# A change to a kernel

A Trainium2 kernel in raw Bass. Each change is traced through the code before it is run; then its result is given, and at the end why.

## The inputs

From the reference program:

~~~python
kernel_name = 'mk_adaln_ffn_d1_seqx_r4_237bf5'
_drawn_inputs = setup_inputs
def setup_inputs(seed: int=0):
    np.random.seed(seed)
    _w = jnp.asarray
    def _rec_inputs():
        import jax
        import jax.numpy as jnp
        _rk = jax.random.key(seed)
        x = -7.109e-05 + 0.9999 * jax.random.normal(jax.random.fold_in(_rk, 1), (128, 64, 1024), jnp.float32)
        _lenS = 64 - jax.random.randint(jax.random.fold_in(_rk, 7), (128,), 0, max(1, 64 // 4) + 1, jnp.int32)
        _lenS2 = 64 - jax.random.randint(jax.random.fold_in(_rk, 8), (128,), 0, max(1, 64 // 4) + 1, jnp.int32)
        itok_B_0_15 = jax.random.randint(jax.random.fold_in(_rk, 11), (128,), 0, 16, jnp.int32)
        return (x, itok_B_0_15)
    x, itok_B_0_15 = _rec_inputs()
    def _L0_cond_setup():
        import jax, jax.numpy as jnp
        import numpy as np
        B, C, T = (64, 64, 1024)
        S, D = (16, 64)
        key = jax.random.key(seed)
        k1, k2, k3 = jax.random.split(key, 3)
        x = jax.random.normal(k1, (B, C, T), dtype=jnp.float32)
        condition = jax.random.randint(k2, (B,), 0, S, dtype=jnp.int64)
        bound = float(np.sqrt(6.0 / C))
        weights = jax.random.uniform(k3, (S, C, D), dtype=jnp.float32, minval=-bound, maxval=bound)
        return {'x': x, 'condition': condition, 'weights': weights}
    _L0_cond_all = _L0_cond_setup()
    _L0_cond_in = {k: v for k, v in _L0_cond_all.items() if k in ('weights',)}
    del _L0_cond_all
    def _L0_ffn_setup():
        import jax, jax.numpy as jnp
        import numpy as np
        B, S, IN, OUT = (4, 512, 1024, 1024)
        key = jax.random.key(seed)
        k_x, k_w, k_s, k_b = jax.random.split(key, 4)
        x = jax.random.normal(k_x, (B, S, IN), dtype=jnp.float16)
        w_q = jax.random.randint(k_w, (IN, OUT), -128, 128, dtype=jnp.int32).astype(jnp.int8)
        scale = (jax.random.uniform(k_s, (OUT,), dtype=jnp.float32) * 0.02 + 0.001).astype(jnp.float16)
        bias = jax.random.normal(k_b, (OUT,), dtype=jnp.float16)
        return {'x': x, 'w_q': w_q, 'scale': scale, 'bias': bias}
    _L0_ffn_all = _L0_ffn_setup()
    _L0_ffn_in = {k: v for k, v in _L0_ffn_all.items() if k in ('w_q', 'scale', 'bias')}
    del _L0_ffn_all
    return {'x': x, 'itok_B_0_15': itok_B_0_15, 'L0_cond_weights': _L0_cond_in['weights'], 'L0_ffn_w_q': _L0_ffn_in['w_q'], 'L0_ffn_scale': _L0_ffn_in['scale'], 'L0_ffn_bias': _L0_ffn_in['bias']}
def setup_inputs(seed=0):
    import zlib
    import numpy as np
    out = dict(_drawn_inputs(seed))
    spreads = {}
    factors = {}
    for name, (base, spread) in spreads.items():
        noise = np.random.default_rng([zlib.crc32(name.encode()), seed]).standard_normal(out[name].shape)
        drawn = base * np.exp(spread * noise) if base else spread * noise
        out[name] = jnp.asarray(drawn.astype(out[name].dtype))
    for name, factor in factors.items():
        out[name] = (out[name] * factor).astype(out[name].dtype)
    return out
~~~

## The kernel

This version passes the check below.

~~~python
import concourse.bass as bass
from concourse import mybir
from contextlib import ExitStack
def cond_ffn_residual(
    nc: bass.Bass,
    x: bass.AP,
    cond: bass.AP,
    cond_w: bass.AP,
    w_q_words: bass.AP,
    scale: bass.AP,
    bias: bass.AP,
    out: bass.AP,
):
    fp32 = mybir.dt.float32
    fp32r = mybir.dt.float32r
    fp16 = mybir.dt.float16
    int8 = mybir.dt.int8
    int32 = mybir.dt.int32
    ALU = mybir.AluOpType
    ACT = mybir.ActivationFunctionType
    P = 128
    B, C, T = x.shape
    S, _, D = cond_w.shape
    O = bias.shape[0]
    BP = P // C
    PAIRS = B // BP
    KT = T // P
    NH = 512
    HALVES = O // NH
    SLOTS = 4
    ROUNDS = PAIRS // SLOTS
    YS = 2
    DMA = 16
    x_pairs = x.rearrange("(n b) c t -> n (b c) t", b=BP)
    out_pairs = out.rearrange("(n b) d o -> n (b d) o", b=BP)
    cond_w_rows = cond_w.rearrange("s c d -> (s c) d")
    ctx = ExitStack()
    with ctx:
        def sb(name, shape, dt):
            return ctx.enter_context(nc.sbuf_tensor(name, shape, dt))
        def pb(name, shape, dt):
            return ctx.enter_context(nc.psum_tensor(name, shape, dt))
        def sem(name):
            return ctx.enter_context(nc.semaphore(name))
        cond_sb = sb("cond_sb", [1, B], int32)
        wq_words = sb("wq_words", [P, KT, O // 4], int32)
        wq_sb = wq_words[:, :, :].bitcast(int8)
        wq16 = sb("wq16", [P, KT, O], fp16)
        w16 = sb("w16", [P, KT, O], fp16)
        w = sb("w", [P, KT, O], fp32r)
        scale_bc = sb("scale_bc", [P, O], fp16)
        bias_bc = sb("bias_bc", [P, O], fp16)
        xs = [sb(f"xs{s}", [P, T], fp32) for s in range(SLOTS)]
        cw = [sb(f"cw{s}", [P, D], fp32) for s in range(SLOTS)]
        res = [sb(f"res{s}", [P, O], fp32) for s in range(SLOTS)]
        y_hi = [sb(f"y_hi{s}", [P, KT, BP, D], fp32r) for s in range(YS)]
        y_lo = [sb(f"y_lo{s}", [P, KT, BP, D], fp32r) for s in range(YS)]
        y_ps = [pb(f"y_ps{b}", [P, KT, D], fp32) for b in range(BP)]
        z_ps = [[pb(f"z_ps{s}_{h}", [P, NH], fp32) for h in range(HALVES)] for s in range(YS)]
        s_cond = sem("cond_loaded")
        s_scale = sem("scale_loaded")
        s_bias = sem("bias_loaded")
        s_wq = [sem(f"wq_loaded{k}") for k in range(KT)]
        s_wq16 = sem("wq16_ready")
        s_w16 = sem("w16_ready")
        s_w = sem("w_ready")
        s_x = [sem(f"x_loaded{s}") for s in range(SLOTS)]
        s_cw = [sem(f"cw_loaded{s}") for s in range(SLOTS)]
        s_y = sem("y_done")
        s_yhi = sem("y_hi_ready")
        s_ylo = sem("y_lo_ready")
        s_z = sem("z_half_done")
        s_xb = sem("x_plus_bias_ready")
        s_res = sem("result_half_ready")
        s_out = [sem(f"out_stored{s}") for s in range(SLOTS)]
        block = ctx.enter_context(nc.Block())
        def rounds(eng, body):
            body(0, True, False)
            with eng.Fori(1, ROUNDS - 1) as r:
                body(r, False, False)
            body(ROUNDS - 1, False, True)
        @block.sync
        def _(sp):
            sp.dma_start(cond_sb[:, :], cond.rearrange("(a b) -> a b", a=1)).then_inc(s_cond, DMA)
            def load(pair, s):
                sp.dma_start(xs[s][:, :], x_pairs[bass.ds(pair, 1), :, :].rearrange("a p t -> (a p) t")
                             ).then_inc(s_x[s], DMA)
                for b in range(BP):
                    c = sp.value_load(cond_sb[0:1, bass.ds(pair * BP + b, 1)], min_val=0, max_val=S - 1)
                    sp.dma_start(cw[s][b * C:(b + 1) * C, :],
                                 cond_w_rows[bass.ds(c * C, C), :]).then_inc(s_cw[s], DMA)
            sp.dma_start(xs[0][:, :], x_pairs[0, :, :]).then_inc(s_x[0], DMA)
            sp.wait_ge(s_cond, DMA)
            for b in range(BP):
                c = sp.value_load(cond_sb[0:1, b:b + 1], min_val=0, max_val=S - 1)
                sp.dma_start(cw[0][b * C:(b + 1) * C, :],
                             cond_w_rows[bass.ds(c * C, C), :]).then_inc(s_cw[0], DMA)
            for s in range(1, SLOTS):
                load(s, s)
            def body(r, first, last):
                for s in range(SLOTS):
                    pair = r * SLOTS + s
                    if not last:
                        sp.wait_ge(s_y, pair + 1)
                        sp.wait_ge(s_xb, pair + 1)
                        load(pair + SLOTS, s)
                    sp.wait_ge(s_res, HALVES * (pair + 1))
                    sp.dma_start(out_pairs[bass.ds(pair, 1), :, :].rearrange("a p o -> (a p) o"),
                                 res[s][:, :]).then_inc(s_out[s], DMA)
            rounds(sp, body)
            for s in range(SLOTS):
                sp.wait_ge(s_out[s], DMA * ROUNDS)
        @block.gpsimd
        def _(pool):
            pool.wait_ge(s_bias, DMA)
            def body(r, first, last):
                for s in range(SLOTS):
                    pair = r * SLOTS + s
                    pool.wait_ge(s_x[s], DMA * (r + 1))
                    if not first:
                        pool.wait_ge(s_out[s], DMA * r)
                    nc.gpsimd.tensor_tensor(res[s][:, :], xs[s][:, :], bias_bc[:, :], ALU.add
                                            ).then_inc(s_xb, 1)
            rounds(pool, body)
        @block.scalar
        def _(act):
            act.dma_start(scale_bc[:, :], scale.rearrange("(a o) -> a o", a=1).to_broadcast([P, O])
                          ).then_inc(s_scale, DMA)
            for k in range(KT):
                act.dma_start(wq_words[:, k, :], w_q_words[k * P:(k + 1) * P, :]).then_inc(s_wq[k], DMA)
            act.dma_start(bias_bc[:, :], bias.rearrange("(a o) -> a o", a=1).to_broadcast([P, O])
                          ).then_inc(s_bias, DMA)
            for k in range(KT):
                act.wait_ge(s_wq[k], DMA)
                nc.scalar.activation(wq16[:, k, :], wq_sb[:, k, :], ACT.Copy).then_inc(s_wq16, 1)
            def body(r, first, last):
                for s in range(SLOTS):
                    pair = r * SLOTS + s
                    act.wait_ge(s_y, pair + 1)
                    if not first or s >= YS:
                        act.wait_ge(s_z, HALVES * (pair - YS + 1))
                    for b in range(BP):
                        nc.scalar.activation(y_hi[s % YS][:, :, b, :], y_ps[b][:, :, :], ACT.Copy
                                             ).then_inc(s_yhi, 1)
            rounds(act, body)
        @block.vector
        def _(dve):
            dve.wait_ge(s_scale, DMA)
            for k in range(KT):
                dve.wait_ge(s_wq16, k + 1)
                nc.vector.tensor_tensor(w16[:, k, :], wq16[:, k, :], scale_bc[:, :], ALU.mult
                                        ).then_inc(s_w16, 1)
                dve.wait_ge(s_w16, k + 1)
                nc.vector.tensor_copy(w[:, k, :], w16[:, k, :]).then_inc(s_w, 1)
            def split(pair, s, first):
                if not (first and s < YS):
                    dve.wait_ge(s_z, HALVES * (pair - YS + 1))
                for b in range(BP):
                    dve.wait_ge(s_yhi, BP * pair + b + 1)
                    nc.vector.tensor_tensor(y_lo[s % YS][:, :, b, :], y_ps[b][:, :, :],
                                            y_hi[s % YS][:, :, b, :].bitcast(fp32), ALU.subtract
                                            ).then_inc(s_ylo, 1)
            split(0, 0, True)
            def body(r, first, last):
                for s in range(SLOTS):
                    pair = r * SLOTS + s
                    if not (last and s == SLOTS - 1):
                        split(pair + 1, (s + 1) % SLOTS, first and s < SLOTS - 1)
                    dve.wait_ge(s_xb, pair + 1)
                    for h in range(HALVES):
                        dve.wait_ge(s_z, HALVES * pair + h + 1)
                        nc.vector.tensor_tensor(res[s][:, h * NH:(h + 1) * NH], z_ps[s % YS][h][:, :],
                                                res[s][:, h * NH:(h + 1) * NH], ALU.add
                                                ).then_inc(s_res, 1)
            rounds(dve, body)
        @block.tensor
        def _(pe):
            def stage1(pair, s, r, first):
                pe.wait_ge(s_x[s], DMA * (r + 1))
                pe.wait_ge(s_cw[s], BP * DMA * (r + 1))
                if not first:
                    pe.wait_ge(s_ylo, BP * pair)
                for k in range(KT):
                    for b in range(BP):
                        c = slice(b * C, (b + 1) * C)
                        last = nc.tensor.matmul(y_ps[b][:, k, :], xs[s][c, k * P:(k + 1) * P], cw[s][c, :],
                                                start=True, stop=True)
                last.then_inc(s_y, 1)
            def stage2(pair, s, first, first_pair):
                pe.wait_ge(s_yhi, BP * (pair + 1))
                pe.wait_ge(s_ylo, BP * (pair + 1))
                if not (first and s < YS):
                    pe.wait_ge(s_res, HALVES * (pair - YS + 1))
                for h in range(HALVES):
                    for k in range(KT):
                        if first_pair and h == 0:
                            pe.wait_ge(s_w, k + 1)
                        for part in (y_hi,):
                            last = nc.tensor.matmul(z_ps[s % YS][h][:, :],
                                                    part[s % YS][:, k, :, :].rearrange("p b d -> p (b d)"),
                                                    w[:, k, h * NH:(h + 1) * NH],
                                                    start=(k == 0 and part is y_hi),
                                                    stop=(k == KT - 1))
                    last.then_inc(s_z, 1)
            stage1(0, 0, 0, True)
            def body(r, first, last):
                for s in range(SLOTS):
                    pair = r * SLOTS + s
                    if not (last and s == SLOTS - 1):
                        stage1(pair + 1, (s + 1) % SLOTS, r + (s + 1) // SLOTS, False)
                    stage2(pair, s, first, first and s == 0)
            rounds(pe, body)
_INS = ['x', 'itok_B_0_15', 'L0_cond_weights', 'L0_ffn_w_q', 'L0_ffn_scale', 'L0_ffn_bias']
_OUTS = [((128, 64, 1024), 'float32')]
def kernel(**inputs):
    import numpy as _np
    import concourse.bacc as _bacc
    from concourse import mybir as _mybir
    from concourse.bass_utils import run_bass_kernel_spmd as _run
    nc = _bacc.Bacc("TRN2", target_bir_lowering=False, num_devices=1)
    arrays, args = {}, []
    for name in _INS:
        a = _np.ascontiguousarray(inputs[name])
        if a.dtype == _np.int8:
            a = a.view(_np.int32)
        arrays[f"in_{name}_dram"] = a
        args.append(nc.dram_tensor(f"in_{name}_dram", a.shape, _mybir.dt.from_np(a.dtype), kind="ExternalInput").ap())
    for i, (shape, dtype) in enumerate(_OUTS):
        dt = _mybir.dt.from_np(_np.dtype(dtype))
        args.append(nc.dram_tensor(f"out_{i}_dram", shape, dt, kind="ExternalOutput").ap())
    cond_ffn_residual(nc, *args)
    r = _run(nc, [arrays], core_ids=[0])
    got = tuple(r.results[0][f"out_{i}_dram"] for i in range(len(_OUTS)))
    return got[0]
~~~

## The check

Each version is built for the chip and then run in the instruction-level simulator with its race detector on. The run must end, and the outputs must be finite and agree with the reference within bounds. A version can fail by a data race, a semaphore race, a deadlock, NaN or inf, wrong values, a read of memory that it has not written, or a refusal by the build. The simulator fills memory that was never written with NaN and refuses most reads of bytes that still belong to an earlier tile.

## Change 1, to the kernel above

~~~diff
--- before.py
+++ after.py
@@ -19,21 +19,39 @@
     ALU = mybir.AluOpType
     ACT = mybir.ActivationFunctionType
     P = 128
+    Q = 32
+    NQ = P // Q
     B, C, T = x.shape
-    S, _, D = cond_w.shape
+    _, S, D = cond_w.shape
     O = bias.shape[0]
     BP = P // C
     PAIRS = B // BP
     KT = T // P
+    TQ = T // NQ
     NH = 512
     HALVES = O // NH
     SLOTS = 4
     ROUNDS = PAIRS // SLOTS
-    YS = 2
+    TWO = 2
+    GP = HALVES * BP
     DMA = 16
+    WG = 2
+    WARM = 16
+    ACT_WIDENS = [1, 4]
+    ACT_LAG = 2
+    DVE_WIDENS = [k for k in range(KT) if k not in ACT_WIDENS]
     x_pairs = x.rearrange("(n b) c t -> n (b c) t", b=BP)
     out_pairs = out.rearrange("(n b) d o -> n (b d) o", b=BP)
-    cond_w_rows = cond_w.rearrange("s c d -> (s c) d")
+    wq_tiles = w_q_words.rearrange("(g k t) o -> k g t o", g=NQ, t=Q)
+    def rows(b):
+        return slice(b * C, (b + 1) * C)
+    def cols(h):
+        return slice(h * NH, (h + 1) * NH)
+    def exists(pair):
+        return 0 <= pair < PAIRS if isinstance(pair, int) else True
+    def at_least(eng, semaphore, value):
+        if not isinstance(value, int) or value > 0:
+            eng.wait_ge(semaphore, value)
     ctx = ExitStack()
     with ctx:
         def sb(name, shape, dt):
@@ -43,6 +61,8 @@
         def sem(name):
             return ctx.enter_context(nc.semaphore(name))
         cond_sb = sb("cond_sb", [1, B], int32)
+        table = sb("table", [P, S, D], fp32)
+        parts = sb("parts", [P, S, 3 * D], fp32r)
         wq_words = sb("wq_words", [P, KT, O // 4], int32)
         wq_sb = wq_words[:, :, :].bitcast(int8)
         wq16 = sb("wq16", [P, KT, O], fp16)
@@ -50,166 +70,259 @@
         w = sb("w", [P, KT, O], fp32r)
         scale_bc = sb("scale_bc", [P, O], fp16)
         bias_bc = sb("bias_bc", [P, O], fp16)
-        xs = [sb(f"xs{s}", [P, T], fp32) for s in range(SLOTS)]
-        cw = [sb(f"cw{s}", [P, D], fp32) for s in range(SLOTS)]
+        table_load = sb("table_load", [P, 1], fp32)
+        idle = sb("idle", [P, NH], fp16)
+        xq = [sb(f"xq{s}", [P, NQ, TQ], fp32) for s in range(SLOTS)]
+        xt = [sb(f"xt{s}", [P, KT, P], fp32) for s in range(TWO)]
+        xt_hi = [sb(f"xt_hi{s}", [P, KT, P], fp32r) for s in range(TWO)]
+        xt_lo = [sb(f"xt_lo{s}", [P, KT, P], fp32r) for s in range(TWO)]
+        gg = [[sb(f"gg{s}_{b}", [P, O], fp32r) for b in range(BP)] for s in range(TWO)]
+        cw = [[sb(f"cw{s}_{b}", [P, 2 * D], fp32r) for b in range(BP)] for s in range(TWO)]
+        low = sb("low", [P, O], fp32)
+        both = [sb(f"both{s}", [P, O], fp32) for s in range(TWO)]
         res = [sb(f"res{s}", [P, O], fp32) for s in range(SLOTS)]
-        y_hi = [sb(f"y_hi{s}", [P, KT, BP, D], fp32r) for s in range(YS)]
-        y_lo = [sb(f"y_lo{s}", [P, KT, BP, D], fp32r) for s in range(YS)]
-        y_ps = [pb(f"y_ps{b}", [P, KT, D], fp32) for b in range(BP)]
-        z_ps = [[pb(f"z_ps{s}_{h}", [P, NH], fp32) for h in range(HALVES)] for s in range(YS)]
+        g_ps = [pb(f"g_ps{h}", [P, NH], fp32) for h in range(HALVES)]
+        o_ps = [pb(f"o_ps{b}", [P, O], fp32) for b in range(BP)]
         s_cond = sem("cond_loaded")
+        s_table = sem("table_loaded")
         s_scale = sem("scale_loaded")
         s_bias = sem("bias_loaded")
-        s_wq = [sem(f"wq_loaded{k}") for k in range(KT)]
+        s_wq = [sem(f"wq_loaded{g}") for g in range(KT // WG)]
         s_wq16 = sem("wq16_ready")
         s_w16 = sem("w16_ready")
-        s_w = sem("w_ready")
+        s_w_act = sem("w_by_act_ready")
+        s_w_dve = sem("w_by_dve_ready")
+        s_idle = sem("idle_zeroed")
+        s_thi = sem("table_high_ready")
+        s_tlo = sem("table_low_ready")
+        s_xq = [sem(f"xq_loaded{s}") for s in range(SLOTS)]
         s_x = [sem(f"x_loaded{s}") for s in range(SLOTS)]
-        s_cw = [sem(f"cw_loaded{s}") for s in range(SLOTS)]
-        s_y = sem("y_done")
-        s_yhi = sem("y_hi_ready")
-        s_ylo = sem("y_lo_ready")
-        s_z = sem("z_half_done")
+        s_xt = sem("xt_ready")
+        s_xthi = sem("xt_hi_ready")
+        s_xtlo = sem("xt_lo_ready")
+        s_g = sem("g_half_done")
+        s_ghi = sem("g_hi_ready")
+        s_glo = sem("g_lo_ready")
+        s_cw = sem("cw_ready")
+        s_o = sem("o_batch_done")
+        s_low = sem("low_ready")
+        s_both = sem("both_ready")
         s_xb = sem("x_plus_bias_ready")
-        s_res = sem("result_half_ready")
+        s_res = sem("result_ready")
         s_out = [sem(f"out_stored{s}") for s in range(SLOTS)]
         block = ctx.enter_context(nc.Block())
-        def rounds(eng, body):
-            body(0, True, False)
+        def rounds(eng, period, extra):
+            def one(r):
+                for s in range(SLOTS):
+                    period(r * SLOTS + s, s, r)
+            one(0)
             with eng.Fori(1, ROUNDS - 1) as r:
-                body(r, False, False)
-            body(ROUNDS - 1, False, True)
+                one(r)
+            one(ROUNDS - 1)
+            for s in range(extra):
+                period(PAIRS + s, s, ROUNDS)
         @block.sync
         def _(sp):
+            def pair_of(ap, pair):
+                return ap[pair, :, :] if isinstance(pair, int) else (
+                    ap[bass.ds(pair, 1), :, :].rearrange("a p t -> (a p) t"))
+            def load_quarters(pair, s):
+                for q in range(NQ):
+                    sp.dma_start(xq[s][:, q, :],
+                                 pair_of(x_pairs, pair)[q * Q:(q + 1) * Q, :].rearrange("c (g t) -> g c t", g=NQ)
+                                 ).then_inc(s_xq[s], DMA)
+            def load_x(pair, s):
+                sp.dma_start(res[s][:, :], pair_of(x_pairs, pair)).then_inc(s_x[s], DMA)
+            def load_wq(k):
+                sp.dma_start(wq_words[:, k, :], wq_tiles[k, :, :, :]).then_inc(s_wq[k // WG], DMA)
+            sp.dma_start(scale_bc[:, :], scale.rearrange("(a o) -> a o", a=1).to_broadcast([P, O])
+                         ).then_inc(s_scale, DMA)
+            for k in range(WG):
+                load_wq(k)
+            load_quarters(0, 0)
+            for k in range(WG, KT):
+                load_wq(k)
+            load_quarters(1, 1)
             sp.dma_start(cond_sb[:, :], cond.rearrange("(a b) -> a b", a=1)).then_inc(s_cond, DMA)
-            def load(pair, s):
-                sp.dma_start(xs[s][:, :], x_pairs[bass.ds(pair, 1), :, :].rearrange("a p t -> (a p) t")
-                             ).then_inc(s_x[s], DMA)
-                for b in range(BP):
-                    c = sp.value_load(cond_sb[0:1, bass.ds(pair * BP + b, 1)], min_val=0, max_val=S - 1)
-                    sp.dma_start(cw[s][b * C:(b + 1) * C, :],
-                                 cond_w_rows[bass.ds(c * C, C), :]).then_inc(s_cw[s], DMA)
-            sp.dma_start(xs[0][:, :], x_pairs[0, :, :]).then_inc(s_x[0], DMA)
-            sp.wait_ge(s_cond, DMA)
             for b in range(BP):
-                c = sp.value_load(cond_sb[0:1, b:b + 1], min_val=0, max_val=S - 1)
-                sp.dma_start(cw[0][b * C:(b + 1) * C, :],
-                             cond_w_rows[bass.ds(c * C, C), :]).then_inc(s_cw[0], DMA)
-            for s in range(1, SLOTS):
-                load(s, s)
-            def body(r, first, last):
-                for s in range(SLOTS):
-                    pair = r * SLOTS + s
-                    if not last:
-                        sp.wait_ge(s_y, pair + 1)
-                        sp.wait_ge(s_xb, pair + 1)
-                        load(pair + SLOTS, s)
-                    sp.wait_ge(s_res, HALVES * (pair + 1))
-                    sp.dma_start(out_pairs[bass.ds(pair, 1), :, :].rearrange("a p o -> (a p) o"),
-                                 res[s][:, :]).then_inc(s_out[s], DMA)
-            rounds(sp, body)
+                sp.dma_start(table[rows(b), :, :], cond_w).then_inc(s_table, DMA)
+            sp.dma_start(bias_bc[:, :], bias.rearrange("(a o) -> a o", a=1).to_broadcast([P, O])
+                         ).then_inc(s_bias, DMA)
+            load_x(0, 0)
+            for s in range(2, SLOTS):
+                load_quarters(s, s)
+            def period(pair, s, r):
+                if exists(pair + SLOTS):
+                    sp.wait_ge(s_xt, pair + 1)
+                    load_quarters(pair + SLOTS, s)
+                if exists(pair + 1):
+                    t = (s + 1) % SLOTS
+                    at_least(sp, s_out[t], DMA * (r + (s + 1) // SLOTS))
+                    load_x(pair + 1, t)
+                if exists(pair - 2):
+                    t = (s - 2) % SLOTS
+                    sp.wait_ge(s_res, pair - 1)
+                    sp.dma_start(pair_of(out_pairs, pair - 2), res[t][:, :]).then_inc(s_out[t], DMA)
+            rounds(sp, period, 2)
             for s in range(SLOTS):
                 sp.wait_ge(s_out[s], DMA * ROUNDS)
         @block.gpsimd
         def _(pool):
-            pool.wait_ge(s_bias, DMA)
-            def body(r, first, last):
-                for s in range(SLOTS):
-                    pair = r * SLOTS + s
+            def take_low(pair, two):
+                pool.wait_ge(s_xt, pair + 1)
+                pool.wait_ge(s_xthi, pair + 1)
+                nc.gpsimd.tensor_tensor(xt_lo[two][:, :, :], xt[two][:, :, :], xt_hi[two][:, :, :].bitcast(fp32),
+                                        ALU.subtract).then_inc(s_xtlo, 1)
+            take_low(0, 0)
+            def period(pair, s, r):
+                if exists(pair - 2):
+                    t = (s - 2) % SLOTS
+                    pool.wait_ge(s_xb, pair - 1)
+                    pool.wait_ge(s_both, BP * (pair - 1))
+                    nc.gpsimd.tensor_tensor(res[t][:, :], res[t][:, :], both[s % TWO][:, :], ALU.add
+                                            ).then_inc(s_res, 1)
+                if exists(pair + 1):
+                    at_least(pool, s_g, HALVES * pair)
+                    take_low(pair + 1, (s + 1) % TWO)
+                if exists(pair):
+                    if isinstance(pair, int) and pair == 0:
+                        pool.wait_ge(s_bias, DMA)
                     pool.wait_ge(s_x[s], DMA * (r + 1))
-                    if not first:
-                        pool.wait_ge(s_out[s], DMA * r)
-                    nc.gpsimd.tensor_tensor(res[s][:, :], xs[s][:, :], bias_bc[:, :], ALU.add
+                    nc.gpsimd.tensor_tensor(res[s][:, :], res[s][:, :], bias_bc[:, :], ALU.add
                                             ).then_inc(s_xb, 1)
-            rounds(pool, body)
+            rounds(pool, period, 2)
         @block.scalar
         def _(act):
-            act.dma_start(scale_bc[:, :], scale.rearrange("(a o) -> a o", a=1).to_broadcast([P, O])
-                          ).then_inc(s_scale, DMA)
+            def take_high(pair, two):
+                act.wait_ge(s_xt, pair + 1)
+                nc.scalar.activation(xt_hi[two][:, :, :], xt[two][:, :, :], ACT.Copy).then_inc(s_xthi, 1)
+            def pick(pair, two):
+                for b in range(BP):
+                    c = act.value_load(cond_sb[0:1, bass.ds(pair * BP + b, 1)], min_val=0, max_val=S - 1)
+                    nc.scalar.activation(cw[two][b][:, :],
+                                         parts[:, bass.ds(c, 1), b * D:(b + 2) * D].bitcast(fp32)
+                                         .rearrange("p a d -> p (a d)"), ACT.Copy).then_inc(s_cw, 1)
+            def g_high(pair, two, h):
+                act.wait_ge(s_g, HALVES * pair + h + 1)
+                for b in range(BP):
+                    nc.scalar.activation(gg[two][b][rows(b), cols(h)], g_ps[h][rows(b), :], ACT.Copy
+                                         ).then_inc(s_ghi, 1)
+            act.wait_ge(s_idle, 1)
+            nc.scalar.activation(table_load[:, :], idle[:, 0:1], ACT.Copy)
             for k in range(KT):
-                act.dma_start(wq_words[:, k, :], w_q_words[k * P:(k + 1) * P, :]).then_inc(s_wq[k], DMA)
-            act.dma_start(bias_bc[:, :], bias.rearrange("(a o) -> a o", a=1).to_broadcast([P, O])
-                          ).then_inc(s_bias, DMA)
-            for k in range(KT):
-                act.wait_ge(s_wq[k], DMA)
+                act.wait_ge(s_wq[k // WG], DMA * WG)
                 nc.scalar.activation(wq16[:, k, :], wq_sb[:, k, :], ACT.Copy).then_inc(s_wq16, 1)
-            def body(r, first, last):
-                for s in range(SLOTS):
-                    pair = r * SLOTS + s
-                    act.wait_ge(s_y, pair + 1)
-                    if not first or s >= YS:
-                        act.wait_ge(s_z, HALVES * (pair - YS + 1))
+                if k - ACT_LAG in ACT_WIDENS:
+                    act.wait_ge(s_w16, k - ACT_LAG + 1)
+                    nc.scalar.activation(w[:, k - ACT_LAG, :], w16[:, k - ACT_LAG, :], ACT.Copy).then_inc(s_w_act, 1)
+                if k == 1:
+                    take_high(0, 0)
+            act.wait_ge(s_table, BP * DMA)
+            for at in (0, 2 * D):
+                nc.scalar.activation(parts[:, :, at:at + D], table[:, :, :], ACT.Copy).then_inc(s_thi, 1)
+            act.wait_ge(s_cond, DMA)
+            def period(pair, s, r):
+                if exists(pair - 1):
+                    g_high(pair - 1, (s - 1) % TWO, 1)
+                if exists(pair + 1):
+                    at_least(act, s_g, HALVES * pair)
+                    take_high(pair + 1, (s + 1) % TWO)
+                if exists(pair):
+                    at_least(act, s_o, BP * (pair - 1))
+                    if isinstance(pair, int) and pair == 0:
+                        act.wait_ge(s_tlo, 1)
+                        act.wait_ge(s_thi, 2)
+                    pick(pair, s % TWO)
+                    g_high(pair, s % TWO, 0)
+                if exists(pair - 1):
                     for b in range(BP):
-                        nc.scalar.activation(y_hi[s % YS][:, :, b, :], y_ps[b][:, :, :], ACT.Copy
-                                             ).then_inc(s_yhi, 1)
-            rounds(act, body)
+                        act.wait_ge(s_o, BP * (pair - 1) + b + 1)
+                        at_least(act, s_both, BP * (pair - 2) + b + 1)
+                        nc.scalar.activation(low[rows(b), :], o_ps[b][rows(1 - b), :], ACT.Copy
+                                             ).then_inc(s_low, 1)
+            rounds(act, period, 1)
         @block.vector
         def _(dve):
+            nc.vector.memset(idle[:, :], 0.0).then_inc(s_idle, 1)
+            def transpose(pair, s, r, two):
+                dve.wait_ge(s_xq[s], DMA * NQ * (r + 1))
+                nc.vector.transpose(xt[two][:, :, :].rearrange("p j (q c) -> p q j c", c=Q),
+                                    xq[s][:, :, :].rearrange("p q (j t) -> p q j t", t=Q)).then_inc(s_xt, 1)
+            def g_low(pair, two, h):
+                for b in range(BP):
+                    dve.wait_ge(s_ghi, GP * pair + BP * h + b + 1)
+                    nc.vector.tensor_tensor(gg[two][b][rows(1 - b), cols(h)], g_ps[h][rows(b), :],
+                                            gg[two][b][rows(b), cols(h)].bitcast(fp32), ALU.subtract
+                                            ).then_inc(s_glo, 1)
             dve.wait_ge(s_scale, DMA)
             for k in range(KT):
                 dve.wait_ge(s_wq16, k + 1)
                 nc.vector.tensor_tensor(w16[:, k, :], wq16[:, k, :], scale_bc[:, :], ALU.mult
                                         ).then_inc(s_w16, 1)
-                dve.wait_ge(s_w16, k + 1)
-                nc.vector.tensor_copy(w[:, k, :], w16[:, k, :]).then_inc(s_w, 1)
-            def split(pair, s, first):
-                if not (first and s < YS):
-                    dve.wait_ge(s_z, HALVES * (pair - YS + 1))
-                for b in range(BP):
-                    dve.wait_ge(s_yhi, BP * pair + b + 1)
-                    nc.vector.tensor_tensor(y_lo[s % YS][:, :, b, :], y_ps[b][:, :, :],
-                                            y_hi[s % YS][:, :, b, :].bitcast(fp32), ALU.subtract
-                                            ).then_inc(s_ylo, 1)
-            split(0, 0, True)
-            def body(r, first, last):
-                for s in range(SLOTS):
-                    pair = r * SLOTS + s
-                    if not (last and s == SLOTS - 1):
-                        split(pair + 1, (s + 1) % SLOTS, first and s < SLOTS - 1)
-                    dve.wait_ge(s_xb, pair + 1)
-                    for h in range(HALVES):
-                        dve.wait_ge(s_z, HALVES * pair + h + 1)
-                        nc.vector.tensor_tensor(res[s][:, h * NH:(h + 1) * NH], z_ps[s % YS][h][:, :],
-                                                res[s][:, h * NH:(h + 1) * NH], ALU.add
-                                                ).then_inc(s_res, 1)
-            rounds(dve, body)
+                if k in DVE_WIDENS:
+                    dve.wait_ge(s_w16, k + 1)
+                    nc.vector.tensor_copy(w[:, k, :], w16[:, k, :]).then_inc(s_w_dve, 1)
+                if k == 0:
+                    transpose(0, 0, 0, 0)
+            transpose(1, 1, 0, 1)
+            dve.wait_ge(s_thi, 1)
+            nc.vector.tensor_tensor(parts[:, :, D:2 * D], table[:, :, :], parts[:, :, 0:D].bitcast(fp32),
+                                    ALU.subtract).then_inc(s_tlo, 1)
+            def period(pair, s, r):
+                if exists(pair - 1):
+                    g_low(pair - 1, (s - 1) % TWO, 1)
+                if exists(pair + 2):
+                    dve.wait_ge(s_xtlo, pair + 1)
+                    transpose(pair + 2, (s + 2) % SLOTS, r + (s + 2) // SLOTS, s % TWO)
+                if exists(pair):
+                    g_low(pair, s % TWO, 0)
+                if exists(pair - 1):
+                    at_least(dve, s_res, pair - 2)
+                    for b in range(BP):
+                        dve.wait_ge(s_o, BP * (pair - 1) + b + 1)
+                        dve.wait_ge(s_low, BP * (pair - 1) + b + 1)
+                        nc.vector.tensor_tensor(both[(s - 1) % TWO][rows(b), :], o_ps[b][rows(b), :],
+                                                low[rows(b), :], ALU.add).then_inc(s_both, 1)
+            rounds(dve, period, 1)
         @block.tensor
         def _(pe):
-            def stage1(pair, s, r, first):
-                pe.wait_ge(s_x[s], DMA * (r + 1))
-                pe.wait_ge(s_cw[s], BP * DMA * (r + 1))
-                if not first:
-                    pe.wait_ge(s_ylo, BP * pair)
+            def stage2(pair, two, h, first_pair):
                 for k in range(KT):
-                    for b in range(BP):
-                        c = slice(b * C, (b + 1) * C)
-                        last = nc.tensor.matmul(y_ps[b][:, k, :], xs[s][c, k * P:(k + 1) * P], cw[s][c, :],
+                    if first_pair:
+                        if k in DVE_WIDENS:
+                            pe.wait_ge(s_w_dve, DVE_WIDENS.index(k) + 1)
+                        else:
+                            pe.wait_ge(s_w_act, ACT_WIDENS.index(k) + 1)
+                    for part in (xt_hi, xt_lo):
+                        last = nc.tensor.matmul(g_ps[h][:, :], part[two][:, k, :], w[:, k, cols(h)],
+                                                start=(k == 0 and part is xt_hi),
+                                                stop=(k == KT - 1 and part is xt_lo))
+                last.then_inc(s_g, 1)
+            def stage3(pair, two):
+                for b in range(BP):
+                    for h in range(HALVES):
+                        last = nc.tensor.matmul(o_ps[b][:, cols(h)], cw[two][b][:, :], gg[two][b][:, cols(h)],
                                                 start=True, stop=True)
-                last.then_inc(s_y, 1)
-            def stage2(pair, s, first, first_pair):
-                pe.wait_ge(s_yhi, BP * (pair + 1))
-                pe.wait_ge(s_ylo, BP * (pair + 1))
-                if not (first and s < YS):
-                    pe.wait_ge(s_res, HALVES * (pair - YS + 1))
-                for h in range(HALVES):
-                    for k in range(KT):
-                        if first_pair and h == 0:
-                            pe.wait_ge(s_w, k + 1)
-                        for part in (y_hi,):
-                            last = nc.tensor.matmul(z_ps[s % YS][h][:, :],
-                                                    part[s % YS][:, k, :, :].rearrange("p b d -> p (b d)"),
-                                                    w[:, k, h * NH:(h + 1) * NH],
-                                                    start=(k == 0 and part is y_hi),
-                                                    stop=(k == KT - 1))
-                    last.then_inc(s_z, 1)
-            stage1(0, 0, 0, True)
-            def body(r, first, last):
-                for s in range(SLOTS):
-                    pair = r * SLOTS + s
-                    if not (last and s == SLOTS - 1):
-                        stage1(pair + 1, (s + 1) % SLOTS, r + (s + 1) // SLOTS, False)
-                    stage2(pair, s, first, first and s == 0)
-            rounds(pe, body)
+                    last.then_inc(s_o, 1)
+            pe.wait_ge(s_idle, 1)
+            for _ in range(WARM):
+                nc.tensor.matmul(g_ps[0][:, :], idle[:, 0:P], idle[:, :], start=True, stop=True)
+            def period(pair, s, r):
+                first_pair = isinstance(pair, int) and pair == 0
+                if exists(pair):
+                    pe.wait_ge(s_xthi, pair + 1)
+                    pe.wait_ge(s_xtlo, pair + 1)
+                    at_least(pe, s_glo, GP * (pair - 1) + BP)
+                    stage2(pair, s % TWO, 0, first_pair)
+                if exists(pair - 1):
+                    pe.wait_ge(s_ghi, GP * pair)
+                    pe.wait_ge(s_glo, GP * pair)
+                    pe.wait_ge(s_cw, BP * pair)
+                    at_least(pe, s_both, BP * (pair - 1))
+                    stage3(pair - 1, (s - 1) % TWO)
+                if exists(pair):
+                    stage2(pair, s % TWO, 1, False)
+            rounds(pe, period, 1)
 _INS = ['x', 'itok_B_0_15', 'L0_cond_weights', 'L0_ffn_w_q', 'L0_ffn_scale', 'L0_ffn_bias']
 _OUTS = [((128, 64, 1024), 'float32')]
 def kernel(**inputs):
@@ -223,6 +336,8 @@
         a = _np.ascontiguousarray(inputs[name])
         if a.dtype == _np.int8:
             a = a.view(_np.int32)
+        if name == 'L0_cond_weights':
+            a = _np.ascontiguousarray(a.transpose(1, 0, 2))
         arrays[f"in_{name}_dram"] = a
         args.append(nc.dram_tensor(f"in_{name}_dram", a.shape, _mybir.dt.from_np(a.dtype), kind="ExternalInput").ap())
     for i, (shape, dtype) in enumerate(_OUTS):
~~~

### Trace

1. The diff, in order.
- Constants: `Q=32`, `NQ=4`, `TQ=256`, `GP=4`, and the widening lists; `S, D` now come from a (C, S, D) table.
- Helpers: `wq_tiles`, `rows`, `cols`, `exists`, `at_least`.
- Buffers: adds `table`, `parts`, `xq`, `xt`, `xt_hi`, `xt_lo`, `gg`, `low`, `both`, `idle`, `table_load`, and redefines `cw`. PSUM becomes `g_ps` (2 tensors) and `o_ps` (2 tensors of 4 KiB).
- Semaphores are replaced; `rounds` gains trailing periods.
- All five engine programs are rewritten: x is transposed, multiplied by w, then contracted with the table.
- The host transposes the table.

2. Space. PSUM: 2 + 2×2 = 6 banks of 8. SBUF per partition is about 184 KB: w 32768, wq16 and w16 16384 each, wq 8192, xq, gg and res 16384 each, the xt family 24576, parts 12288, the rest under 25 KB. That stands well below 208 KiB.

3. Do the time indices agree? `load_quarters` puts x[q·32+c, g·256+t] at partition g·32+c, column (q, t). The DVE transpose works in 32×32 blocks, as the Trainium skill says, so xt[(g,t), j, q·32+c] holds x[q·32+c, g·256+j·32+t]. `"(g k t) o -> k g t o"` puts weight row g·256+k·32+t at partition (g,t) of tile k. With j = k the rows agree. Both views of the transpose keep 32-long innermost runs. The DMA source is [4,32,256] against [128,256]: equal elements in equal order. The Trainium skill does not say whether the builder takes the unequal ranks.

4. Does stage 3 give W^T·g? `parts` is [hi, lo, hi]. For b=0 `cw` is [hi, lo]; for b=1 it is [lo, hi]. `gg[.][b]` holds g high in `rows(b)` and g low in `rows(1 - b)`; the table is loaded into both partition halves, so K=128 sums hi and lo of g. `o_ps[b][rows(b)]` is the table's high part and `rows(1 - b)` its low part; their sum lands in `rows(b)`. The algebra is right, and both orders of the two contractions are equal.

5. Operands. ACT and DVE write partitions at 64 from inputs at 0 and the reverse. DVE's `g_low` and `both` each have one PSUM and one SBUF input, so no pair of SBUF inputs starts in different quadrants. Pool touches SBUF only. Each matmul output is 512 fp32 in one bank. ACT and DVE read `o_ps` over two banks; the skill's advanced page allows one instruction to read several banks. fp32r operands are written as fp32r by ACT, DVE or Pool.

6. DMA counts. `s_wq[g]` takes two loads and is waited at 32; `s_table` two, at 32; `s_xq[s]` four per round, at 64(r+1). Each is a full total, which the Trainium skill requires for landed data. Can a later round's increments fill an earlier wait? `load_quarters(pair + 4)` waits `s_xt >= pair+1`, after the DVE's wait on that slot. No.

7. Startup. ACT converts wq16[k]; at k=1 `take_high(0,0)` waits `s_xt` 1, which DVE gives after k=0. At k=3 and 6 ACT widens tiles 1 and 4, waiting `s_w16` 2 and 5, available from wq16 already converted. PE waits `s_w_dve` by index in [0,2,3,5,6,7] and `s_w_act` by index in [1,4]. DVE reads `table` after `s_thi` 1, which follows ACT's wait on `s_table`. `pick(0)` waits `s_tlo` and both `s_thi`, and `s_cond` precedes `value_load`. `idle` is set before its two users.

8. x buffers, at pair 5. `take_high(6)` waits `s_g` 10, so pair 4's matmuls, the last readers of slot 0, are done; those matmuls had waited `s_xtlo` 5, so Pool's read of `xt_hi` is done too. `take_low(6)` waits `s_g` 10 likewise. DVE's transpose of pair 7 into slot 1 waits `s_xtlo` 6, after ACT and Pool read pair 5.

9. g banks. The order of `s_ghi` and `s_glo` is h0 of p, then h1 of p. At p=5 PE waits `s_glo` 4·4+2=18 before rewriting `g_ps[0]`: h0 of pair 4 is read. Before h1 it has waited `s_glo` 20 for stage 3, so `g_ps[1]` is free. At p=0 the values are negative and skipped; the warm matmuls share PE's order. Does ACT's b=1 read meet DVE's b=0 read in one bank? They use partitions 64–127 and 0–63, and the Trainium skill's PSUM page says different quadrants run clean. The two readers of one half are ordered by `s_ghi`.

10. gg and cw. ACT waits `s_o >= 2(p-1)` before `pick(p)` and `g_high(p,0)`; at p=5 that is 8, so stage 3 of pair 3, the last use of slot 1, is done. DVE's writes follow through `s_ghi`.

11. Output side. Stage 3 of p-1 waits `s_both` 2(p-1), so pair p-2's banks are read; `low` readers come before `both`. ACT rewrites `low[rows(b)]` after `s_both` 2(p-2)+b+1, exactly the prior read; at p=1 this is -1 and 0, skipped. DVE rewrites `both` slot after `s_res` p-2, covering pair p-3. Pool picks `both[s % TWO]`, the parity of p-2, after `s_both` 2(p-1). `s_low` orders DVE behind ACT on `o_ps[b]`.

12. `res`. Loading pair p+1 waits `s_out[t]` 16·(r+(s+1)//4): at pair 3, 16 for slot 0, whose store was issued in period 2. Pool adds the bias after `s_x`, and the result after `s_xb` p-1. The store waits `s_res` p-1.

13. Is there a cycle? In period p: ACT `g_high(p-1,1)` needs PE's h1 of p-1; DVE `g_low(p-1,1)` needs ACT; PE's first half of p needs `take_low(p)`, placed in Pool's period p-1, which needs ACT's `take_high(p)` of period p-1 and DVE's transpose from period p-2. PE stage 3 needs `pick(p-1)`. ACT's `low(p-1)` comes last, after `g_high(p,0)`, which needs only PE's first half of p, issued before stage 3. Pool's `res` add for p-2 needs DVE's period p-1. Every edge points backward or to an earlier line.

14. Ends. The Fori covers rounds 1–14, pairs 4–59; pair+4 reaches 63. The last round's pairs are ints, so loads stop at 63. Pair 64 ends g high, low, stage 3 and `both` of 63; Pool and SP run 64 and 65 for results 62 and 63. The final waits are 16·16 per slot.

15. The trace finds no fault. The riskiest new access is ACT and DVE reading one `g_ps` bank together, closed by the split `g_ps[h][rows(b), :]` at partition 64 and the wait on `s_ghi`. What stays open is the builder's acceptance of the 4-D block transpose and of the unequal DMA ranks. The forecast is a pass.

Verdict before the run: it passes the check (chance of passing: 79 in 100).

### Result

The version passed the check.

## Why change 1 passed

A near version failed with a data race:

~~~text
RaceCondition: Single-core race (core 0)
READ(res0) without proper synchronization with prior op WRITE(res0) which is Pool instruction #8, but this READ is only synchronized with Pool instructions through #7.
Prior Instruction I-300 :  PL TensorTensor wait:S[x_loaded0]>=16 out=[dt.float32@res0_set:[[1024, 128], [1, 1024]]] in=[dt.float32@res0_set:[[1024, 128], [1, 1024]], dt.float16@bias_bc_set:[[1024, 128], [1, 1024]]] op=AluOpType.add  update:S[x_plus_bias_ready]++1
[cut]
~~~

From that version to this one:

~~~diff
--- before.py
+++ after.py
@@ -178,4 +178,5 @@
                 if exists(pair - 2):
                     t = (s - 2) % SLOTS
+                    pool.wait_ge(s_xb, pair - 1)
                     pool.wait_ge(s_both, BP * (pair - 1))
                     nc.gpsimd.tensor_tensor(res[t][:, :], res[t][:, :], both[s % TWO][:, :], ALU.add
~~~

The place to break was Pool's in-place use of `res`. In one period Pool writes `res[s]` with the bias added. Two periods later, at `pair - 2`, it reads that tile and adds `both`.

What keeps this right is `pool.wait_ge(s_xb, pair - 1)`. Each bias add ends in `.then_inc(s_xb, 1)`, so the value `pair - 1` covers pairs 0 to `pair - 2`. In period 2 the wait is for 1, which is the bias add of pair 0 into `res0`.

The near version lacked only that line. Its message names the prior write: a Pool TensorTensor, I-300, with in-place `res0`, `bias_bc` and an update of `x_plus_bias_ready`. It says the read was synchronized with Pool only through #7, while the write is #8. The reader is not printed, but the added wait guards the result add, which in period 2 is the first read of `res0` after that write. The remaining `s_both` wait counts DVE's work and does not cover that bias add.

The deciding rule, from the message and the one-line repair, is that Pool program order alone does not order a read after an earlier Pool write. The GPSIMD page says consecutive Pool instructions are no barrier between cores, and its stated stale read is for partitions that a different core wrote. Both adds here cover the same 128 partitions. No chip run of the near version is shown.

The trace in hindsight. Step 12 decided it: "the result after `s_xb` p-1" is the line that the near version lacked. The step quoted the wait without naming the Pool-after-Pool hazard that it closes, and step 15 called the shared `g_ps` reads riskiest instead.



Recounted: 6 PSUM banks; 183,812 SBUF bytes; `s_glo` 18 and 20, `s_g` 10 and `s_o` 8 at pair 5; pairs 4–59 in the Fori.

Step 3 left the unequal DMA ranks open, and step 15 added the 4-D block transpose. The pass settles both for the build and the simulator only.

To carry over. When a change has Pool rewrite a tile in place and read it again in a later Pool instruction, check that a wait or an explicit drain orders the reader after the earlier Pool write, since the checker does not accept Pool's program order for it.
